# A change to a kernel

A Trainium2 kernel in Tile. Each change is traced through the code before it is run; then its result is given, and at the end why.

## The inputs

The reference program's inputs, by name, type and shape:

~~~text
x: float32 [6250, 128]
src: int32 [206250]
dst: int32 [206250]
edge_attr_96: float32 [206250, 96]
L0_gnn_W1l: float32 [128, 128]
L0_gnn_b1l: float32 [128]
L0_gnn_W1r: float32 [128, 128]
L0_gnn_b1r: float32 [128]
L0_gnn_a1: float32 [4, 32]
L0_gnn_c1: float32 [128]
L0_gnn_g1: float32 [128]
L0_gnn_be1: float32 [128]
L0_gnn_W2l: float32 [128, 128]
L0_gnn_b2l: float32 [128]
L0_gnn_W2r: float32 [128, 128]
L0_gnn_b2r: float32 [128]
L0_gnn_a2: float32 [4, 32]
L0_gnn_c2: float32 [128]
L0_gnn_g2: float32 [128]
L0_gnn_be2: float32 [128]
L0_gnn_W3l: float32 [128, 128]
L0_gnn_b3l: float32 [128]
L0_gnn_W3r: float32 [128, 128]
L0_gnn_b3r: float32 [128]
L0_gnn_a3: float32 [1, 128]
L0_gnn_c3: float32 [128]
L0_gnn_g3: float32 [128]
L0_gnn_be3: float32 [128]
L1_gnn_u: float32 [64, 64]
L1_gnn_W1: float32 [288, 256]
L1_gnn_b1: float32 [256]
L1_gnn_gamma: float32 [256]
L1_gnn_beta: float32 [256]
L1_gnn_W2: float32 [256, 128]
L1_gnn_b2: float32 [128]
~~~

## The kernel

This version passes the check below. Parts that the changes do not touch are left out, as marked.

~~~python
from contextlib import ExitStack
import concourse.bass as bass
import concourse.tile as tile
from concourse import bass_isa, mybir
from concourse.bass import ds
from concourse.masks import make_identity
from concourse._compat import with_exitstack
F32 = mybir.dt.float32
BF16 = mybir.dt.bfloat16
I32 = mybir.dt.int32
AF = mybir.ActivationFunctionType
ALU = mybir.AluOpType
AX = mybir.AxisListType
ET = mybir.EngineType
PSUM = bass.MemoryType.PSUM
DRAM = bass.MemoryType.DRAM
P = 128
N, E, F, FE = 6250, 206250, 128, 96
NB = (N + P - 1) // P
NPAD = NB * P
BIG = 1.0e30
EPS = 1e-5
HEADS = (4, 4, 1)
WB = 3
NW = NB // WB
WBLK = tuple(range(w * WB, (w + 1) * WB if w + 1 < NW else NB) for w in range(NW))
SW = 1 + NW
KR = (48, 31, 29, 28, 27, 26, 24, 24, 23, 23, 22, 22, 22, 21, 21, 21, 20, 20, 20, 20, 19, 19, 19, 18, 18,
# ... lines 29 to 32 left out
KMAX = max(KD)
# ... lines 34 to 38 left out
XM = F + HEADS[0]
LW = tuple(2 * F + H for H in HEADS)
CW_ = KR[0] + NW
RW = LW[0] + F + CW_
EP = CH * XM // FE
ES = 4 * F // FE
# ... lines 45 to 47 left out
TPW = P + max(LW)
ORDER = [b for i in range(1, 25) for b in (NB - i, i)]
# ... lines 50 to 58 left out
def gnn_kernel(ctx: ExitStack, tc: tile.TileContext, t, out):
    nc = tc.nc
    const = ctx.enter_context(tc.tile_pool(name="const", bufs=1))
    dram = ctx.enter_context(tc.tile_pool(name="dram", bufs=1, space=DRAM))
    ident = const.tile([P, P], F32, name="ident")
    make_identity(nc, ident)
    ones = const.tile([1, P], F32, name="ones")
    nc.vector.memset(ones, 1.0)
    epst = const.tile([P, 1], F32, name="epst")
    nc.vector.memset(epst, EPS)
    io_row = const.tile([P, P], F32, name="io_row")
    nc.gpsimd.iota(io_row, pattern=[[1, P]], base=0, channel_multiplier=0,
                   allow_small_or_imprecise_dtypes=True)
# ... lines 72 to 100 stand in the diff
    ohd = dram.tile([NPAD, NB * P], BF16, name="ohd")
    pkd = dram.tile([NB * NW, P], BF16, name="pkd")
    hd = dram.tile([P, 2, NPAD], F32, name="hd")
    xp = dram.tile([NPAD, F], F32, name="xp")
    fin_x = dram.tile([NPAD, F], F32, name="fin_x")
    fin_e = dram.tile([NPAD, FE], F32, name="fin_e")
    def rows(d, b):
        return d[b * P:(b + 1) * P, :]
    def moments(pool, v):
        s6 = pool.tile([P, 6], F32, name="s6")
        nc.vector.bn_stats(s6, v)
        s2 = pool.tile([P, 2], F32, name="s2")
        nc.vector.bn_aggr(s2, s6)
        sd = pool.tile([P, 1], F32, name="sd")
        nc.scalar.activation(sd, s2[:, 1:2], AF.Sqrt, bias=epst)
        return s2, sd
    def scaled(pool, o, v, mom):
        s2, sd = mom
        nc.vector.reciprocal(sd, sd)
        nc.vector.tensor_scalar(o, v, s2[:, 0:1], sd, op0=ALU.subtract, op1=ALU.mult)
    def normed(pool, o, v):
        scaled(pool, o, v, moments(pool, v))
    padneg = const.tile([P, 1], F32, name="padneg")
    nc.vector.tensor_scalar(padneg, io_node[:, 0:1], float(N - (NB - 1) * P), -BIG, op0=ALU.is_ge, op1=ALU.mult)
    def products(pool, pp, l, h, b):
        L = LW[l]
        tp = pp.tile([P, TPW], F32, name="tp")
        pt, pl = tp[:, :P], tp[:, P:P + L]
        nc.tensor.transpose(pt, h, ident)
# ... lines 130 to 136 stand in the diff
            nc.vector.tensor_scalar(lin[:, 2 * F:], lin[:, 2 * F:], padneg, None, op0=ALU.add)
        return lin
    ids_i = const.tile([P, NB], I32, name="ids_i")
    degs = const.tile([P, NB], F32, name="degs")
    first = const.tile([P, NB], F32, name="first")
    nfast = const.tile([P, 1], I32, name="nfast")
    with tc.tile_pool(name="pre", bufs=1) as rp, tc.tile_pool(name="prew", bufs=2) as rw, \
            tc.tile_pool(name="n0", bufs=3) as np0, tc.tile_pool(name="n0p", bufs=2, space=PSUM) as npp, \
            tc.tile_pool(name="prep", bufs=1, space=PSUM) as pp:
        def first_sources(b):
# ... lines 147 to 151 left out
            lin = products(np0, npp, 0, h, b)
            nc.sync.dma_start(out=rows(xl[0], b), in_=lin[:, F:])
            nc.sync.dma_start(out=rows(rec, b)[:, :LW[0]], in_=lin)
            nc.sync.dma_start(out=rows(rec, b)[:, LW[0]:LW[0] + F], in_=h)
# ... lines 156 to 165 left out
        nc.sync.dma_start(out=trow_i[:, NT - 1:], in_=t["dst"][(NT - 1) * P:(NT - 1) * P + 1].unsqueeze(0))
# ... lines 167 to 169 left out
        for c in range(0, NT, 512):
            w = min(512, NT - c)
            pb = pp.tile([P, 512], F32, name="tot", bufs=2)
            nc.tensor.matmul(pb[:, :w], lhsT=ones, rhs=trow[:, c:c + w], start=True, stop=True)
            nc.vector.tensor_copy(tb[:, c:c + w], pb[:, :w])
        PP = 125
        W = E // PP
        d2 = rp.tile([PP, W + 1], I32, name="d2")
        nc.scalar.dma_start(out=d2[:, :W], in_=t["dst"].rearrange("(p w) -> p w", p=PP))
        nc.vector.memset(d2[:, W:], N)
        nc.scalar.dma_start(out=d2[:PP - 1, W:], in_=t["dst"].rearrange("(p w) -> p w", p=PP)[1:, 0:1])
        bad = rp.tile([P, 4], F32, name="bad")
        nc.vector.memset(bad, 0.0)
        falls = rp.tile([PP, W], BF16, name="falls")
        nc.vector.tensor_tensor(falls, d2[:, 1:], d2[:, :W], op=ALU.is_lt)
        nc.vector.tensor_reduce(bad[:PP, 0:1], falls, AX.X, ALU.max)
# ... lines 186 to 194 left out
        UQ = 7
        NQB = NB // UQ
        srcw = rp.tile([P, NB, KMAX], I32, name="srcw")
        for q in range(NQB):
            qs = slice(q * UQ, (q + 1) * UQ)
            for b in range(q * UQ, (q + 1) * UQ):
                junk = rw.tile([P, NT], BF16, name="junk")
                nc.scalar.activation(junk, tb, AF.Sign, bias=edge[:, b:b + 1], scale=-1.0,
                                     accum_out=c1[:, b:b + 1])
            nc.vector.tensor_scalar(off[:, qs], c1[:, qs], float(P // 2), float((NT - 2) * (P // 2)),
                                    op0=ALU.mult, op1=ALU.add)
# ... lines 206 to 208 left out
            for j in range(UQ):
                b = q * UQ + j
                nc.gpsimd.indirect_dma_start(
                    out=win[:, j, :], out_offset=None, in_=t["dst"].unsqueeze(1),
                    in_offset=bass.IndirectOffsetOnAxis(ap=off_i[:, b:b + 1], axis=0))
            less = rw.tile([P, UQ, P], F32, name="less")
            nc.vector.tensor_tensor(less, win, io_node[:, qs].unsqueeze(2).to_broadcast([P, UQ, P]),
                                    op=ALU.is_lt)
            nc.vector.tensor_reduce(rs[:, qs], less, AX.X, ALU.add)
# ... lines 218 to 220 left out
            for b in range(q * UQ, (q + 1) * UQ):
                nc.gpsimd.indirect_dma_start(
                    out=srcw[:, b, :], out_offset=None, in_=t["src"].unsqueeze(1),
# ... lines 224 to 226 left out
        nc.vector.tensor_copy(nxt2[:, P - 1:], ident[:, 0:1])
        sh = rp.tile([P, P], F32, name="sh")
        nc.vector.memset(sh, 0.0)
        nc.vector.tensor_copy(sh[:, :P - 1], ident[:, 1:])
        pn = pp.tile([P, NB], F32, name="pn")
# ... lines 232 to 259 left out
        for q in range(NQB):
# ... lines 261 to 277 left out
            rest = rw.tile([P, UQ, 2, KMAX], F32, name="rest")
            lst = rw.tile([P, UQ, KR[0]], F32, name="lst")
# ... lines 280 to 345 left out
            before = pp.tile([P, BW], F32, name="before")
# ... lines 347 to 360 left out
        for q in range(NQB):
# ... lines 362 to 366 left out
            nc.vector.tensor_tensor(ohi, io_row[:, :NB].unsqueeze(1).to_broadcast([P, UQ, NB]),
                                    rhi[:, qs].unsqueeze(2).to_broadcast([P, UQ, NB]), op=ALU.is_equal)
            vals = rw.tile([P, UQ, 4, NB], F32, name="vals")
            for v, x in enumerate((io_node, rs, dg, res)):
                nc.vector.tensor_mul(vals[:, :, v, :], ohi, x[:, qs].unsqueeze(2).to_broadcast([P, UQ, NB]))
# ... lines 372 to 379 left out
        nc.vector.tensor_reduce(bad[:, 1:2], over, AX.X, ALU.add)
        nc.vector.tensor_tensor(over, degs, kd, op=ALU.is_gt)
        nc.vector.tensor_reduce(bad[:, 3:4], over, AX.X, ALU.add)
# ... lines 383 to 385 left out
        nc.vector.tensor_reduce(bad[:, 2:3], over, AX.X, ALU.add)
        pbad = pp.tile([P, 4], F32, name="pn")
        nc.tensor.matmul(pbad, lhsT=onesq, rhs=bad, start=True, stop=True)
        nbad = rp.tile([P, 1], F32, name="nbad")
        nc.vector.tensor_reduce(nbad, pbad, AX.X, ALU.add)
        nc.vector.tensor_scalar(nbad, nbad, 0.5, None, op0=ALU.is_lt)
        nc.vector.tensor_copy(nfast, nbad)
    def mlp_weights(fin):
# ... lines 394 to 396 left out
        w1e = fin.tile([FE, HID], F32, name="w1e")
        nc.sync.dma_start(out=w1e, in_=t["mW1"][F:F + FE, :])
        w1u = fin.tile([64, HID], F32, name="w1u")
        nc.sync.dma_start(out=w1u, in_=t["mW1"][F + FE:, :])
# ... lines 401 to 403 left out
        for k, v in enumerate(("mb1", "gamma", "beta")):
            nc.scalar.dma_start(out=cols[:, k, :], in_=t[v].rearrange("(k p) -> p k", p=P))
        u0 = fin.tile([64, 1], F32, name="u0")
        nc.scalar.dma_start(out=u0, in_=t["u"][0, :].unsqueeze(1))
        ub = fin.tile([P, 2], F32, name="ub")
        return w1x, w1e, w1u, w2, cols, u0, ub
    def batch_norm(pool, k, stats, cols):
        mv = pool.tile([P, 2], F32, name="mv")
        nc.vector.bn_aggr(mv, stats.rearrange("p c s -> p (c s)"))
        sg = pool.tile([P, 2], F32, name=f"sg{k}")
        nc.scalar.activation(sg[:, 0:1], mv[:, 1:2], AF.Sqrt, bias=epst)
# ... lines 415 to 419 left out
    def put_rows(dst, group, ids, src):
        put = nc.gpsimd.indirect_dma_start(
            out=dst, out_offset=bass.IndirectOffsetOnAxis(ap=ids, axis=0), in_=src, in_offset=None)
        tc.declare_no_dep(put.ins, group=group, reason="rows of different nodes")
        tc.add_to_no_dep_group(group, put.ins)
    sres = const.tile([P, ROFF[-1]], I32, name="sres")
    negh = const.tile([P, NB, NW], F32, name="negh")
    class Pools:
        def __init__(self, s, tag, spaces):
            for name, bufs, space in spaces:
                kw = {"space": PSUM} if space else {}
                setattr(self, name, s.enter_context(tc.tile_pool(name=tag + name, bufs=bufs, **kw)))
    class Block:
        def __init__(self, k, l, b):
            self.k, self.l, self.b = k, l, b
            self.H, self.X, self.R = HEADS[l], F + HEADS[l], KR[b]
            self.K1 = SW + self.R
# ... lines 437 to 439 left out
        def begin(self):
            k, l, b = self.k, self.l, self.b
            self.ga = k.ga.tile([P, SW, self.X], F32, name="ga", padded_shape=[P, SW, XM])
            if l:
                self.xrs = k.wk.tile([P, F], F32, name="xrs")
                nc.sync.dma_start(out=self.xrs, in_=rows(ox[l], b)[:, :F])
                nc.sync.dma_start(out=self.ga[:, 0, :], in_=rows(ox[l], b)[:, F:])
            else:
                self.xrs = self.rc[:, :F]
                nc.scalar.copy(self.ga[:, 0, :], self.rc[:, F:LW[0]])
        def gather(self):
            b = self.b
            self.g = []
            for c, n in self.tiles:
                g = self.k.big.tile([P, n * self.X], F32, name="g", padded_shape=[P, CH * XM])
# ... lines 455 to 460 left out
                self.g.append(g)
            parts = list(zip(self.g, self.tiles))
            if len(parts) == 1:
                g, (c, n) = parts[0]
                m = n // 2
                parts = [(g[:, :m, :], (c, m)), (g[:, m:, :], (c + m, n - m))]
            self.parts = [(self.ga, (0, SW))] + parts
        def targets(self):
            H = self.H
# ... lines 470 to 476 stand in the diff
            k, X = self.k, self.X
            for w0 in range(ws.start, ws.stop, 3):
                n = min(3, ws.stop - w0)
                pg = k.pg.tile([P, 3, X], F32, name="pg", padded_shape=[P, 3, XM])
                for w in range(w0, w0 + n):
                    todo = [(j, i) for j in range(len(WBLK[w])) for i in range(3)]
                    for j, i in todo:
                        o = j * NW + w if j < WB else WB * NW + j - WB
                        nc.tensor.matmul(pg[:, w - w0, :], lhsT=oh[:, o, :], rhs=tab[:, WBLK[w][j], i, :],
                                         start=(j, i) == todo[0], stop=(j, i) == todo[-1])
                nc.scalar.copy(self.ga[:, 1 + w0:1 + w0 + n, :], pg[:, :n, :])
        def logits(self, cst, which):
            H, lg = self.H, self.lg
            for g, (c, n) in self.parts[which]:
                cs = slice(c, c + n)
                z = self.k.one.tile([P, n, F], F32, name="z", padded_shape=[P, SW, F])
                nc.vector.tensor_add(z, g[:, :, :F], self.xrb.unsqueeze(1).to_broadcast([P, n, F]))
                nc.vector.scalar_tensor_tensor(
                    z, z, 0.0, cst[:, 0, :].unsqueeze(1).to_broadcast([P, n, F]), op0=ALU.max, op1=ALU.mult)
                nc.vector.tensor_reduce(lg[:, cs, :], z.rearrange("p k (h c) -> p k h c", h=H), AX.X, ALU.add)
                nc.vector.scalar_tensor_tensor(lg[:, cs, :], g[:, :, F:], 0.25, lg[:, cs, :],
                                               op0=ALU.mult, op1=ALU.add)
        def weights(self):
            H, K1, lg, b = self.H, self.K1, self.lg, self.b
            nc.vector.tensor_add(lg[:, 1:SW, :], lg[:, 1:SW, :],
                                 negh[:, b, :].unsqueeze(2).to_broadcast([P, NW, H]))
            m = self.k.wk.tile([P, H], F32, name="m")
            nc.vector.tensor_reduce(m, lg.rearrange("p k h -> p h k"), AX.X, ALU.max)
            nc.vector.tensor_sub(lg, lg, m.unsqueeze(1).to_broadcast([P, K1, H]))
# ... lines 506 to 512 stand in the diff
            for g, (c, n) in [(self.ga, (0, SW))] + list(zip(self.g, self.tiles)):
                gh = g[:, :, :F].rearrange("p k (h c) -> p k h c", h=H)
                nc.vector.tensor_mul(
                    gh, gh, lg[:, c:c + n, :].unsqueeze(3).to_broadcast([P, n, H, F // H]))
                for i in range(0, n, 4):
# ... lines 518 to 523 stand in the diff
            k, H = self.k, self.H
            self.o = o = k.wk3.tile([P, F], F32, name="o")
            nc.vector.tensor_reduce(o, self.acc.rearrange("p s c -> p c s"), AX.X, ALU.add)
            oh_ = o.rearrange("p (h c) -> p h c", h=H)
            nc.vector.tensor_mul(oh_, oh_, self.den.unsqueeze(2).to_broadcast([P, H, F // H]))
            nc.vector.tensor_add(o, o, cst[:, 1, :])
            self.mom = moments(k.wk3, o)
        def output(self, cst):
            o = self.o
            scaled(self.k.wk3, o, o, self.mom)
            nc.vector.tensor_mul(o, o, cst[:, 2, :])
            nc.vector.tensor_add(o, o, cst[:, 3, :])
            nc.vector.tensor_scalar(o, o, 0.0, None, op0=ALU.max)
        def products(self):
            l, b = self.l + 1, self.b
            self.lin = products(self.k.wk3, self.k.pt, l, self.o, b)
            nc.sync.dma_start(out=rows(ox[l], b), in_=self.lin)
        def put(self):
            l, b = self.l + 1, self.b
            nc.gpsimd.indirect_dma_start(
                out=xl[l], out_offset=bass.IndirectOffsetOnAxis(ap=ids_i[:, b:b + 1], axis=0),
                in_=self.lin[:, F:], in_offset=None)
# ... lines 546 to 552 stand in the diff
            nc.gpsimd.iota(lanes, pattern=[[P, len(WBLK[-1])]], base=-256, channel_multiplier=1,
                           allow_small_or_imprecise_dtypes=True)
            def record(c):
                c.rc = k.rcp.tile([P, RW], F32, name="rc")
                nc.gpsimd.indirect_dma_start(
                    out=c.rc, out_offset=None, in_=rec,
                    in_offset=bass.IndirectOffsetOnAxis(ap=ids_i[:, c.b:c.b + 1], axis=0))
            def unpack(c):
                b, o = c.b, LW[0] + F
                nc.sync.dma_start(out=rows(xp, b), in_=c.rc[:, LW[0]:o])
                nc.scalar.copy(sres[:, ROFF[b]:ROFF[b + 1]], c.rc[:, o:o + KR[b]])
                c.pk = c.rc[:, o + KR[0]:]
                tp = k.pt.tile([P, TPW], F32, name="tp")
# ... lines 566 to 574 stand in the diff
                for j in range(WB):
                    nc.vector.tensor_scalar(oh[:, j * NW:(j + 1) * NW, :], c.pr, lanes[:, j:j + 1], None,
                                            op0=ALU.is_equal)
                for j in range(WB, len(WBLK[-1])):
                    nc.vector.tensor_scalar(oh[:, WB * NW + j - WB, :], c.pr[:, NW - 1, :], lanes[:, j:j + 1],
                                            None, op0=ALU.is_equal)
                nc.sync.dma_start(out=rows(ohd, c.b), in_=oh.rearrange("p j d -> p (j d)"))
                c.oh = oh
            def one_hot_load(c):
                c.oh = k.ohp.tile([P, NB, P], BF16, name="oh")
                nc.sync.dma_start(out=c.oh.rearrange("p j d -> p (j d)"), in_=rows(ohd, c.b))
# ... lines 586 to 595 left out
            for i in range(NE):
                nc.vector.tensor_scalar(est_i[:, i, :], est, float(i * EP), None, op0=ALU.add)
# ... lines 598 to 604 left out
            class Edges:
                def __init__(self, b):
                    self.b = b
                def load(self):
                    self.ea = []
                    for i, o in enumerate(range(0, KD[self.b], EP)):
                        n = min(EP, KD[self.b] - o)
                        ea = k.big.tile([P, n * FE], F32, name="g", padded_shape=[P, CH * XM])
                        ea = ea.rearrange("p (k f) -> p k f", f=FE)
# ... lines 614 to 616 left out
                        self.ea.append((o, n, ea))
                def mask(self, v):
                    b, K = self.b, KD[self.b]
                    vs = k.wk.tile([P, KMAX], F32, name="v")
                    nc.vector.tensor_scalar(vs[:, :K], io_k[:, :K], elo[:, b:b + 1], None, op0=ALU.is_ge)
                    nc.vector.scalar_tensor_tensor(vs[:, :K], io_k[:, :K], ehi[:, b:b + 1], vs[:, :K],
                                                   op0=ALU.is_lt, op1=ALU.mult)
                    nc.scalar.copy(v[:, :K], vs[:, :K])
                    self.v = v
                def sums(self):
                    K = KD[self.b]
                    acc = k.pa.tile([P, 4 * F], F32, name="acc")
                    self.acc = acc[:, :ES * FE].rearrange("p (s f) -> p s f", f=FE)
                    for o, n, ea in self.ea:
                        nc.vector.tensor_mul(ea, ea, self.v[:, o:o + n].unsqueeze(2).to_broadcast([P, n, FE]))
                        for i in range(0, n, ES):
                            r = min(ES, n - i)
                            nc.tensor.matmul(self.acc[:, :r, :], lhsT=ident, rhs=ea[:, i:i + r, :],
                                             start=o + i == 0, stop=o + i + r == K)
                def mean(self):
                    b = self.b
                    es = k.wk.tile([P, FE], F32, name="es")
                    nc.vector.tensor_reduce(es, self.acc.rearrange("p s f -> p f s"), AX.X, ALU.add)
                    nc.vector.tensor_scalar(es, es, rdeg[:, b:b + 1], None, op0=ALU.mult)
                    nc.sync.dma_start(out=rows(fin_e, b), in_=es)
            edges = [Edges(b) for b in ORDER]
            def constants(l):
                cst = k.pc.tile([P, 4, F], F32, name="cst")
                for i, v in enumerate((attb[l], cbc[l], gbc[l], bebc[l])):
                    nc.scalar.copy(cst[:, i, :], v)
                return cst
            def table(l, c):
                X = F + HEADS[l]
                tab = one.tile([P, NB, 3, X], BF16, name="tab", padded_shape=[P, NB, 3, XM])
                done = 0
                for q in range(0, NB, TL):
                    m = min(TL, NB - q)
                    tf = k.big.tile([P, m * X], F32, name="g", padded_shape=[P, CH * XM])
                    tf = tf.rearrange("p (b f) -> p b f", b=m)
                    nc.sync.dma_start(out=tf, in_=xl[l][q * P:(q + m) * P, :].rearrange("(b p) f -> p b f", p=P))
                    for p in range(0, m, TS):
                        u = min(TS, m - p)
                        x = tf[:, p:p + u, :]
                        for i in range(3):
                            part = tab[:, q + p:q + p + u, i, :]
                            nc.scalar.copy(part, x)
                            if i < 2:
                                nc.vector.tensor_sub(x, x, part)
                        n = NW if q + p + u == NB else (q + p + u) // WB
                        n -= (n - done) % 3 if n < NW else 0
# ... lines 667 to 670 left out
            def layer(l, between, end):
                cst = constants(l)
                blocks = [Block(k, l, b) for b in ORDER]
                def at(i):
                    return blocks[i] if i < NB else None
                if l == 0:
                    for c in blocks[:4]:
                        record(c)
                    for c in blocks[:3]:
                        unpack(c)
                    for c in blocks[:2]:
                        one_hots(c)
                else:
                    for c in blocks[:2]:
                        one_hot_load(c)
                for c in blocks[:2]:
                    c.begin()
                blocks[0].gather()
                tab = table(l, blocks[0])
                for c in blocks[:2]:
                    c.targets()
                blocks[0].logits(cst, slice(1, None))
                blocks[0].logits(cst, slice(0, 1))
                blocks[1].windows(tab, blocks[1].oh, range(0, NW))
                if l == 0:
                    one_hots(blocks[2])
# ... lines 697 to 706 stand in the diff
                        if at(i + 4):
                            record(at(i + 4))
                        if n3:
# ... lines 710 to 749 stand in the diff
                k.rcp = rcp
                layer(0, lambda c: None, lambda c: None)
            with tc.manual_schedule():
                layer(1, lambda c: None, lambda c: None)
            fin = s.enter_context(tc.tile_pool(name="slf", bufs=1))
            w1x, w1e, w1u, w2, cols, u0, ub = mlp_weights(fin)
            tu = k.pt.tile([P, TPW], F32, name="tp")
            for i in range(2):
                nc.tensor.matmul(tu[:, i:i + 1], lhsT=w1u[:, i * P:(i + 1) * P], rhs=u0, start=True, stop=True)
            nc.vector.tensor_add(ub, tu[:, :2], cols[:, 0, :])
# ... lines 760 to 797 stand in the diff
                cs = slice(b0 * P, (b0 + m) * P)
                hT = k.big.tile([P, 8 * P], F32, name="g", padded_shape=[P, CH * XM])
                hT = hT.rearrange("p (k n) -> p k n", k=2)
                nc.scalar.dma_start(out=hT[:, :, :m * P], in_=hd[:, :, cs])
                for i in range(2):
                    nc.scalar.activation(hT[:, i, :m * P], hT[:, i, :m * P], AF.Relu, bias=sg[i][:, 1:2],
                                         scale=sg[i][:, 0:1])
                po = k.pp.tile([P, 4 * F], F32, name="q")
                po = po.rearrange("p (s c) -> p s c", s=4)
# ... lines 807 to 810 left out
                y = k.wk3.tile([P, 4, F], F32, name="y")
                nc.sync.dma_start(out=y[:, :m, :], in_=fin_x[cs, :].rearrange("(b p) f -> p b f", p=P))
                nc.vector.tensor_add(y[:, :m, :], po[:, :m, :], y[:, :m, :])
                s6 = k.wk3.tile([P, 4, 6], F32, name="s6y")
                s2 = k.wk3.tile([P, 4, 2], F32, name="s2y")
                for j in range(m):
                    nc.vector.bn_stats(s6[:, j, :], y[:, j, :])
                    nc.vector.bn_aggr(s2[:, j, :], s6[:, j, :])
                sd = k.wk3.tile([P, 4], F32, name="sdy")
                nc.scalar.activation(sd[:, :m], s2[:, :m, 1], AF.Sqrt, bias=epst)
# ... lines 821 to 827 left out
    def general_path():
        s0 = ExitStack()
        gen = s0.enter_context(tc.tile_pool(name="gen", bufs=1))
# ... lines 831 to 841 left out
        for l, H in enumerate(HEADS):
            W = F // H
# ... lines 844 to 846 left out
            for h in range(H):
                nc.scalar.dma_start(out=ac[h * W:(h + 1) * W, h:h + 1],
                                    in_=a[h * W:(h + 1) * W].unsqueeze(1))
            ar = gen.tile([P, H, P], F32, name=f"attr{l}")
            nc.vector.tensor_copy(ar, ac.unsqueeze(2).to_broadcast([P, H, P]))
            attc.append(ac)
            attr.append(ar)
        starts0 = gen.tile([P, NB], F32, name="starts0")
        nrounds = gen.tile([P, 1], I32, name="nrounds")
        with tc.tile_pool(name="rng", bufs=1) as rp, tc.tile_pool(name="rngw", bufs=2) as rw:
            PP = 125
            W = E // PP
            d2 = rp.tile([PP, W], I32, name="d2")
            nc.sync.dma_start(out=d2, in_=t["dst"].rearrange("(p w) -> p w", p=PP))
            bi = rp.tile([PP, W], I32, name="bi")
            nc.vector.tensor_scalar(bi, d2, 7, None, op0=ALU.arith_shift_right)
            bf = rp.tile([PP, W], F32, name="bf")
            nc.vector.tensor_copy(bf, bi)
            up = rp.tile([PP, W], F32, name="up")
            nc.gpsimd.iota(up, pattern=[[1, W]], base=1, channel_multiplier=W,
                           allow_small_or_imprecise_dtypes=True)
            dn = rp.tile([PP, W], F32, name="dn")
            nc.vector.tensor_scalar(dn, up, -1.0, float(E + 1), op0=ALU.mult, op1=ALU.add)
            mx = rp.tile([P, 2, NB], F32, name="mx")
            nc.vector.memset(mx, 0.0)
            for b in range(NB):
                eq = rw.tile([PP, W], F32, name="eq")
                nc.vector.tensor_scalar(eq, bf, float(b), None, op0=ALU.is_equal)
                junk = rw.tile([PP, W], F32, name="junk")
# ... lines 876 to 882 left out
            nc.vector.tensor_scalar(starts0, ends[:, 1, :], -1.0, float(E), op0=ALU.mult, op1=ALU.add)
# ... lines 884 to 887 left out
            nc.vector.tensor_reduce(lm, ln, AX.X, ALU.max)
# ... lines 889 to 893 left out
            nc.vector.tensor_reduce(rr, kc, AX.X, ALU.add)
# ... lines 895 to 898 left out
        state = [dram.tile([NPAD, F + 2 * H], F32, name=f"state{l}") for l, H in enumerate(HEADS)]
        esum = dram.tile([NPAD, 1 + FE], F32, name="esum")
        def gat_out(pool, l, b):
            H = HEADS[l]
            st = pool.tile([P, F + 2 * H], F32, name="st_in")
            nc.sync.dma_start(out=st, in_=rows(state[l], b))
# ... lines 905 to 907 left out
            nc.vector.tensor_mul(o.rearrange("p (h c) -> p h c", h=H),
                                 st[:, :F].rearrange("p (h c) -> p h c", h=H),
                                 rd.unsqueeze(2).to_broadcast([P, H, F // H]))
            nc.vector.tensor_add(o, o, cbc[l])
            normed(pool, o, o)
            nc.vector.tensor_mul(o, o, gbc[l])
            nc.vector.tensor_add(o, o, bebc[l])
            nc.scalar.activation(o, o, AF.Relu)
            return o
        def node_pass(l):
            H = HEADS[l]
            with tc.tile_pool(name=f"np{l}", bufs=3) as pool, \
                    tc.tile_pool(name=f"npp{l}", bufs=2, space=PSUM) as pp:
                for b in range(NB):
                    if l == 0:
# ... lines 923 to 926 left out
                        nc.sync.dma_start(out=h[:n, :], in_=t["x"][b * P:b * P + n, :])
                        es = pool.tile([P, 1 + FE], F32, name="es")
                        nc.gpsimd.memset(es, 0.0)
                        nc.scalar.dma_start(out=rows(esum, b), in_=es)
                    else:
                        h = gat_out(pool, l - 1, b)
                    pt = pp.tile([P, P], F32, name="pt")
                    nc.tensor.transpose(pt, h, ident)
                    hT = pool.tile([P, P], F32, name="hT")
# ... lines 936 to 942 stand in the diff
                    nc.vector.tensor_copy(st[:, :F], lin[:, F:])
                    nc.vector.memset(st[:, F:F + H], 1.0)
                    z = pool.tile([P, F], F32, name="z")
                    nc.vector.tensor_add(z, lin[:, :F], lin[:, F:])
                    nc.vector.scalar_tensor_tensor(z, z, 0.2, z, op0=ALU.mult, op1=ALU.max)
                    nc.vector.tensor_mul(z, z, attb[l])
                    nc.vector.tensor_reduce(st[:, F + H:], z.rearrange("p (h c) -> p h c", h=H),
                                            AX.X, ALU.add)
                    nc.sync.dma_start(out=rows(gxl[l], b), in_=lin[:, F:])
                    nc.sync.dma_start(out=rows(gxr[l], b), in_=lin[:, :F])
                    nc.scalar.dma_start(out=rows(state[l], b), in_=st)
        def edge_pass(l):
            H = HEADS[l]
            first = l == 0
            W = F // H
            XW = F + H + (1 + FE if first else 0)
            starts = gen.tile([P, NB], F32, name=f"cur_starts{l}")
            nc.vector.tensor_copy(starts, starts0)
            rounds = nc.values_load(
                nrounds[0:1, 0:1], min_val=1, max_val=RMAX,
                skip_runtime_bounds_check_because="a count of at least one, and at most RMAX compares")
            with tc.For_i(0, rounds, 1):
# ... lines 965 to 969 left out
                nc.vector.tensor_scalar(starts, starts, float(C), None, op0=ALU.add)
                with tc.For_i(0, NI, 1) as i, ExitStack() as s:
                    big = s.enter_context(tc.tile_pool(name=f"big{l}", bufs=2))
                    one = s.enter_context(tc.tile_pool(name=f"one{l}", bufs=1))
                    wk = s.enter_context(tc.tile_pool(name=f"wk{l}", bufs=2))
                    ps2 = s.enter_context(tc.tile_pool(name=f"ps2{l}", bufs=2, space=PSUM))
                    ps1 = s.enter_context(tc.tile_pool(name=f"ps1{l}", bufs=1, space=PSUM))
# ... lines 977 to 983 left out
                    if first:
                        eas = one.tile([P, UB, 1 + FE], F32, name="eas")
                        nc.scalar.dma_start(out=eas, in_=esum[blk, :].rearrange("(j p) f -> p j f", p=P))
                    for j in range(UB):
# ... lines 988 to 990 left out
                        sidx = wk.tile([P, G], I32, name="sidx")
                        nc.sync.dma_start(out=sidx, in_=t["src"][ds(e0, C)].rearrange("(p g) -> p g", p=P))
                        dcol = wk.tile([P, G], I32, name="dcol")
                        nc.sync.dma_start(out=dcol, in_=t["dst"][ds(e0, C)].rearrange("(p g) -> p g", p=P))
                        drow = big.tile([P, C], I32, name="drow")
                        nc.sync.dma_start(out=drow, in_=t["dst"][ds(e0, C)].partition_broadcast(P))
# ... lines 997 to 1001 left out
                        rel = wk.tile([P, G], F32, name="rel")
                        nc.vector.tensor_scalar(rel, io_col, cur[:, 0, j:j + 1], 16384.0,
                                                op0=ALU.is_lt, op1=ALU.mult)
                        dr = wk.tile([P, G], F32, name="dr")
# ... lines 1006 to 1008 left out
                        mx = wk.tile([P, H, NQ], F32, name="mx")
                        lc = ps1.tile([P, G, H], F32, name="lc")
                        dv = drow.rearrange("n (p g) -> n g p", g=G)
                        for q in range(NQ):
                            gs = slice(q * QT, (q + 1) * QT)
# ... lines 1014 to 1019 left out
                            neg = wk.tile([P, QT * P], F32, name="neg")
                            nc.scalar.activation(neg, onT[:, gs, :].rearrange("n g p -> n (g p)"), AF.Identity,
                                                 bias=negbig, scale=BIG)
# ... lines 1023 to 1026 left out
                            for g in range(QT):
                                nc.tensor.matmul(zp[:, g * P:(g + 1) * P], lhsT=xv[:, q * QT + g, :F], rhs=ident,
                                                 start=False, stop=g == QT - 1)
                            zs = wk.tile([P, QT * P], F32, name="zs")
# ... lines 1031 to 1035 left out
                            for h in range(H):
                                lr = ps2.tile([P, QT * P], F32, name="lr")
                                nc.tensor.matmul(lr, lhsT=attr[l][:, h, :], rhs=zs, start=True, stop=True)
                                junk = wk.tile([P, QT * P], F32, name="junk")
                                nc.vector.tensor_tensor_reduce(
                                    out=junk, in0=lr, in1=neg, scale=1.0, scalar=-BIG, op0=ALU.add,
                                    op1=ALU.max, accum_out=mx[:, h, q:q + 1])
                        mo = st[:, j, F + H:]
                        mn = wk.tile([P, H], F32, name="mn")
# ... lines 1045 to 1061 left out
                            on = wk.tile([P, QT, P], F32, name="on")
# ... lines 1063 to 1082 left out
        with tc.tile_pool(name="go", bufs=3) as pool:
            for b in range(NB):
# ... lines 1085 to 1093 left out
                es = pool.tile([P, 1 + FE], F32, name="es_in")
# ... lines 1095 to 1101 left out
    def general_mlp(s):
        fin = s.enter_context(tc.tile_pool(name="fin", bufs=1))
        wf = s.enter_context(tc.tile_pool(name="wf", bufs=3))
        pf = s.enter_context(tc.tile_pool(name="pf", bufs=2, space=PSUM))
        w1x, w1e, w1u, w2, cols, u0, ub = mlp_weights(fin)
# ... lines 1107 to 1112 left out
        GB = 7
# ... lines 1114 to 1116 left out
        for q in range(NB // GB):
            nc.sync.dma_start(out=x1[:, q * GB:(q + 1) * GB, :],
                              in_=fin_x[q * GB * P:(q + 1) * GB * P, :].rearrange("(b p) f -> p b f", p=P))
            es = wf.tile([P, GB, FE], F32, name="es_in")
            nc.scalar.dma_start(out=es,
                                in_=fin_e[q * GB * P:(q + 1) * GB * P, :].rearrange("(b p) f -> p b f", p=P))
            for j in range(GB):
                b = q * GB + j
                pt = pf.tile([P, P], F32, name="pt")
# ... lines 1126 to 1130 left out
        CW = 512
        NC = (N + CW - 1) // CW
        hT = fin.tile([P, 2, NPAD], F32, name="hT")
        stats = fin.tile([P, 2, NC, 6], F32, name="stats")
        for k in range(2):
            ks = slice(k * P, (k + 1) * P)
            for c in range(NC):
                ns = slice(c * CW, min((c + 1) * CW, N))
                w = ns.stop - ns.start
                ph = pf.tile([P, CW], F32, name="ph")
# ... lines 1141 to 1151 left out
            po = pf.tile([P, F], F32, name="pt")
# ... lines 1153 to 1194 left out
~~~

## The check

Each version is built for the chip and then run in the instruction-level simulator with its race detector on. The run must end, and the outputs must be finite and agree with the reference within bounds. A version can fail by a data race, a semaphore race, a deadlock, NaN or inf, wrong values, a read of memory that it has not written, or a refusal by the build. The simulator fills memory that was never written with NaN and refuses most reads of bytes that still belong to an earlier tile. Tile gives a tile its slot at its first write; tiles of one tag take their slots in the order in which the code first writes them, while other ready work may be reordered; a deadlock over slots is found when the kernel is built. The race detector takes semaphore waits and drains, with what follows from them, as order. Queue order serves between TensorE's matmuls and transposes, except in the row-tile case below; on another engine it does not order a compute instruction's write after an earlier compute instruction's read, whatever the distance. It also counts as data races, when nothing orders them, two engines on one PSUM bank and 32-partition quadrant, reads included; two matmuls from different row tiles of one tiling mode into one bank and quadrant; and two Pool instructions in which different Q7 cores both read or both write the same 16 partitions, the cores being counted from each operand's start partition. A wait on an engine's compute instruction covers its earlier compute instructions. Most reads of SBUF or PSUM bytes last written under another tensor's name are refused, padding included.

## Change 1, to the kernel above

~~~diff
--- before.py
+++ after.py
@@ -72,29 +72,42 @@
     io_node = const.tile([P, NB], F32, name="io_node")
     nc.gpsimd.iota(io_node, pattern=[[P, NB]], base=0, channel_multiplier=1,
                    allow_small_or_imprecise_dtypes=True)
-    wcat, brow, attb, cbc, gbc, bebc = ([] for _ in range(6))
-    for l, H in enumerate(HEADS):
-        k = str(l + 1)
-        w = const.tile([P, LW[l]], F32, name=f"wcat{l}")
-        nc.sync.dma_start(out=w[:, :F], in_=t["W" + k + "r"])
-        nc.sync.dma_start(out=w[:, F:2 * F], in_=t["W" + k + "l"])
-        b = const.tile([1, LW[l]], F32, name=f"brow{l}")
-        nc.scalar.dma_start(out=b[:, :F], in_=t["b" + k + "r"].unsqueeze(0))
-        nc.scalar.dma_start(out=b[:, F:2 * F], in_=t["b" + k + "l"].unsqueeze(0))
-        a = t["a" + k].rearrange("h c -> (h c)")
-        ab = const.tile([P, F], F32, name=f"attb{l}")
-        nc.sync.dma_start(out=ab, in_=a.partition_broadcast(P))
-        for m, u in ((P, w), (1, b)):
-            z = const.tile([P, F], F32, name="watt")
-            nc.vector.tensor_mul(z[:m], u[:, F:2 * F], ab[:m])
-            nc.vector.tensor_reduce(u[:, 2 * F:], z[:m].rearrange("p (h c) -> p h c", h=H), AX.X, ALU.add)
-        vs = []
-        for v in ("c", "g", "be"):
-            vb = const.tile([P, F], F32, name=f"{v}bc{l}")
-            nc.sync.dma_start(out=vb, in_=t[v + k].partition_broadcast(P))
-            vs.append(vb)
-        for lst, x in zip((wcat, brow, attb, cbc, gbc, bebc), (w, b, ab, *vs)):
-            lst.append(x)
+    bparts = []
+    ones3 = const.tile([3, P], BF16, name="ones3")
+    nc.vector.memset(ones3, 1.0)
+    wcat, attb, cbc, gbc, bebc = ([] for _ in range(5))
+    with tc.tile_pool(name="tmp", bufs=1) as tmp:
+        for l, H in enumerate(HEADS):
+            k = str(l + 1)
+            w = const.tile([P, LW[l]], F32, name=f"wcat{l}")
+            nc.sync.dma_start(out=w[:, :F], in_=t["W" + k + "r"])
+            nc.sync.dma_start(out=w[:, F:2 * F], in_=t["W" + k + "l"])
+            b = tmp.tile([1, LW[l]], F32, name="brow", padded_shape=[1, LW[0]])
+            nc.scalar.dma_start(out=b[:, :F], in_=t["b" + k + "r"].unsqueeze(0))
+            nc.scalar.dma_start(out=b[:, F:2 * F], in_=t["b" + k + "l"].unsqueeze(0))
+            a = t["a" + k].rearrange("h c -> (h c)")
+            ab = const.tile([P, F], F32, name=f"attb{l}")
+            nc.sync.dma_start(out=ab, in_=a.partition_broadcast(P))
+            for m, u in ((P, w), (1, b)):
+                z = tmp.tile([P, F], F32, name="watt")
+                nc.vector.tensor_mul(z[:m], u[:, F:2 * F], ab[:m])
+                nc.vector.tensor_reduce(u[:, 2 * F:], z[:m].rearrange("p (h c) -> p h c", h=H), AX.X, ALU.add)
+            vs = []
+            for v in ("c", "g", "be"):
+                vb = const.tile([P, F], F32, name=f"{v}bc{l}")
+                nc.sync.dma_start(out=vb, in_=t[v + k].partition_broadcast(P))
+                vs.append(vb)
+            b3 = const.tile([3, LW[l]], BF16, name=f"b3{l}")
+            for i in range(3):
+                part = tmp.tile([1, LW[0]], BF16, name="bpart")
+                nc.vector.tensor_copy(part[:, :LW[l]], b if i == 0 else rest[:, :LW[l]])
+                nc.sync.dma_start(out=b3[i:i + 1, :], in_=part[:, :LW[l]])
+                if i < 2:
+                    rest = tmp.tile([1, LW[0]], F32, name="brest") if i == 0 else rest
+                    nc.vector.tensor_sub(rest[:, :LW[l]], b if i == 0 else rest[:, :LW[l]], part[:, :LW[l]])
+            bparts.append(b3)
+            for lst, x in zip((wcat, attb, cbc, gbc, bebc), (w, ab, *vs)):
+                lst.append(x)
     xl = [dram.tile([NPAD, F + H], F32, name=f"xl{l}") for l, H in enumerate(HEADS)]
     rec = dram.tile([NPAD, RW], F32, name="rec")
     ox = [None] + [dram.tile([NPAD, LW[l]], F32, name=f"ox{l}") for l in (1, 2)]
@@ -130,7 +143,7 @@
         hT = pool.tile([P, P], F32, name="hT")
         nc.scalar.copy(hT, pt)
         nc.tensor.matmul(pl, lhsT=hT, rhs=wcat[l], start=True, stop=False)
-        nc.tensor.matmul(pl, lhsT=ones, rhs=brow[l], start=False, stop=True)
+        nc.tensor.matmul(pl, lhsT=ones3, rhs=bparts[l], start=False, stop=True)
         lin = pool.tile([P, L], F32, name="lin", padded_shape=[P, max(LW)])
         nc.scalar.copy(lin, pl)
         if b == NB - 1:
@@ -470,7 +483,6 @@
             q = self.k.pp.tile([P, 512], F32, name="q")
             self.xrb = q[:, :F]
             self.lg = q[:, F:F + self.K1 * H].rearrange("p (k h) -> p k h", h=H)
-            self.den = q[:, 436:436 + H]
             self.v = q[:, 440:440 + KMAX]
             nc.scalar.copy(self.xrb, self.xrs)
         def windows(self, tab, oh, ws):
@@ -506,7 +518,7 @@
             nc.vector.tensor_scalar(lg, lg, -1000.0, None, op0=ALU.max)
             nc.scalar.activation(lg, lg, AF.Exp, scale=0.8)
         def weigh(self):
-            H, K1, lg, den = self.H, self.K1, self.lg, self.den
+            H, K1, lg = self.H, self.K1, self.lg
             nc.vector.tensor_scalar(lg[:, 0, :], lg[:, 0, :], 2.0, None, op0=ALU.mult)
             acc = self.k.pa.tile([P, 4 * F], F32, name="acc")
             self.acc = acc.rearrange("p (s c) -> p s c", s=4)
@@ -518,6 +530,7 @@
                     r = min(4, n - i)
                     nc.tensor.matmul(self.acc[:, :r, :], lhsT=ident, rhs=g[:, i:i + r, :F],
                                      start=c + i == 0, stop=c + i + r == K1)
+            self.den = den = self.k.wk.tile([P, H], F32, name="den")
             nc.vector.tensor_reduce(den, lg.rearrange("p k h -> p h k"), AX.X, ALU.add)
             nc.vector.reciprocal(den, den)
         def combine(self, cst):
@@ -546,7 +559,7 @@
     def slots_path():
         with ExitStack() as s:
             k = Pools(s, "sl", (("one", 1, 0), ("ga", 3, 0), ("big", 6, 0), ("wk", 2, 0), ("wk3", 3, 0),
-                                ("ohp", 2, 0), ("pa", 1, 1), ("pt", 2, 1), ("pp", 2, 1), ("pc", 1, 1),
+                                ("ohp", 2, 0), ("pa", 2, 1), ("pt", 1, 1), ("pp", 2, 1), ("pc", 1, 1),
                                 ("pg", 2, 1)))
             one = k.one
             lanes = one.tile([P, len(WBLK[-1])], F32, name="lanes")
@@ -566,9 +579,9 @@
                 nc.tensor.transpose(tp[:NW, :P], c.pk, ident)
                 pkt = k.wk.tile([NW, P], BF16, name="pkt")
                 nc.scalar.copy(pkt, tp[:NW, :P])
-                nc.scalar.dma_start(out=pkd[b * NW:(b + 1) * NW, :], in_=pkt)
+                nc.sync.dma_start(out=pkd[b * NW:(b + 1) * NW, :], in_=pkt)
                 c.pr = k.wk.tile([P, NW, P], BF16, name="pr")
-                nc.scalar.dma_start(out=c.pr, in_=pkd[b * NW:(b + 1) * NW, :].partition_broadcast(P))
+                nc.sync.dma_start(out=c.pr, in_=pkd[b * NW:(b + 1) * NW, :].partition_broadcast(P))
             def one_hots(c):
                 nc.vector.tensor_scalar(negh[:, c.b, :], c.pk, -500.0, -BIG, op0=ALU.is_lt, op1=ALU.mult)
                 oh = k.ohp.tile([P, NB, P], BF16, name="oh")
@@ -697,10 +710,10 @@
                 else:
                     one_hot_load(blocks[2])
                 blocks[1].gather()
-                for i in range(NB):
-                    c, n1, n2, n3 = blocks[i], at(i + 1), at(i + 2), at(i + 3)
+                ed = None
+                for i in range(NB + 1):
+                    c0, c, n1, n2, n3 = at(i - 1) if i else None, at(i), at(i + 1), at(i + 2), at(i + 3)
                     step = l * NB + i
-                    ed = edges[step // 3] if step % 3 == 1 else None
                     if n2:
                         n2.begin()
                     if l == 0:
@@ -710,40 +723,44 @@
                             unpack(n3)
                     elif n3:
                         one_hot_load(n3)
+                    if l < 2 and i > 1:
+                        blocks[i - 2].put()
                     if n2:
                         n2.gather()
-                    if l < 2 and i:
-                        blocks[i - 1].put()
-                    if step % 3 == 0:
+                    if c and step % 3 == 0:
                         edges[step // 3].load()
-                    c.weights()
+                    if c:
+                        c.weights()
+                    if c0:
+                        c0.combine(cst)
                     if n2:
                         n2.windows(tab, n2.oh, range(0, WH))
                     if n1:
                         n1.logits(cst, slice(0, 1))
-                    c.weigh()
                     if ed:
-                        ed.mask(c.v)
+                        ed.mean()
+                        ed = None
+                    if c0:
+                        c0.output(cst)
+                        if l < 2:
+                            c0.products()
+                        between(c0)
+                    if c:
+                        c.weigh()
+                    if n2:
+                        n2.targets()
+                    if c0:
+                        end(c0)
                     if n1:
-                        n1.logits(cst, slice(1, 2))
+                        n1.logits(cst, slice(1, None))
                     if n2:
                         n2.windows(tab, n2.oh, range(WH, NW))
-                    c.combine(cst)
-                    if ed:
+                    if c and step % 3 == 1:
+                        ed = edges[step // 3]
+                        ed.mask((n1 or c).v)
                         ed.sums()
-                    if n1:
-                        n1.logits(cst, slice(2, None))
-                    c.output(cst)
-                    if l < 2:
-                        c.products()
-                    between(c)
-                    if n2:
-                        n2.targets()
-                    if ed:
-                        ed.mean()
                     if l == 0 and n3:
                         one_hots(n3)
-                    end(c)
                 if l < 2:
                     blocks[-1].put()
             with tc.tile_pool(name="slrc", bufs=4) as rcp, tc.manual_schedule():
@@ -760,38 +777,39 @@
             b2b = fin.tile([P, F], F32, name="b2b")
             nc.sync.dma_start(out=b2b, in_=t["mb2"].partition_broadcast(P))
             stats = fin.tile([P, 2, NB, 6], F32, name="stats")
-            def hidden(c):
+            def residual(c):
                 b, o = c.b, c.o
                 xb = k.wk.tile([P, F], F32, name="xb")
                 nc.sync.dma_start(out=xb, in_=rows(xp, b))
-                es = k.wk.tile([P, FE], F32, name="es_in")
-                nc.sync.dma_start(out=es, in_=rows(fin_e, b))
+                c.es = k.wk.tile([P, FE], F32, name="es_in")
+                nc.sync.dma_start(out=c.es, in_=rows(fin_e, b))
                 nc.vector.tensor_add(o, o, xb)
-                normed(k.wk3, o, o)
+                c.mom = moments(k.wk3, o)
+            def hidden(c):
+                b, o = c.b, c.o
+                scaled(k.wk3, o, o, c.mom)
                 tp = k.pt.tile([P, TPW], F32, name="tp")
                 nc.tensor.transpose(tp[:, :P], o, ident)
-                nc.tensor.transpose(tp[:FE, P:2 * P], es, ident)
+                nc.tensor.transpose(tp[:FE, P:2 * P], c.es, ident)
                 xT = k.wk.tile([P, P], F32, name="xT")
                 nc.scalar.copy(xT, tp[:, :P])
                 eT = k.wk.tile([FE, P], F32, name="eT")
                 nc.scalar.copy(eT, tp[:FE, P:2 * P])
                 nc.vector.tensor_add(o, o, b2b)
-                nc.scalar.dma_start(out=rows(fin_x, b), in_=o)
+                nc.sync.dma_start(out=rows(fin_x, b), in_=o)
                 ph = k.pt.tile([P, TPW], F32, name="tp")
-                c.h = k.wk.tile([P, 2, P], F32, name="h")
+                h = k.wk.tile([P, 2, P], F32, name="h")
                 for i in range(2):
                     ks = slice(i * P, (i + 1) * P)
                     nc.tensor.matmul(ph[:, ks], lhsT=w1x[:, ks], rhs=xT, start=True, stop=False)
                     nc.tensor.matmul(ph[:, ks], lhsT=w1e[:, ks], rhs=eT, start=False, stop=True)
-                    nc.scalar.activation(c.h[:, i, :], ph[:, ks], AF.Identity, bias=ub[:, i:i + 1])
-            def hidden_stats(c):
-                b = c.b
+                    nc.scalar.activation(h[:, i, :], ph[:, ks], AF.Identity, bias=ub[:, i:i + 1])
                 n = min(P, N - b * P)
                 for i in range(2):
-                    nc.vector.bn_stats(stats[:, i, b, :], c.h[:, i, :n])
-                nc.sync.dma_start(out=hd[:, :, b * P:(b + 1) * P], in_=c.h)
+                    nc.vector.bn_stats(stats[:, i, b, :], h[:, i, :n])
+                nc.sync.dma_start(out=hd[:, :, b * P:(b + 1) * P], in_=h)
             with tc.manual_schedule():
-                layer(2, hidden, hidden_stats)
+                layer(2, residual, hidden)
             sg = [batch_norm(k.wk, i, stats[:, i, :, :], cols) for i in range(2)]
             for b0 in range(0, NB, 4):
                 m = min(4, NB - b0)
@@ -936,7 +954,7 @@
                     nc.scalar.copy(hT, pt)
                     pl = pp.tile([P, 2 * F], F32, name="pl")
                     nc.tensor.matmul(pl, lhsT=hT, rhs=wcat[l][:, :2 * F], start=True, stop=False)
-                    nc.tensor.matmul(pl, lhsT=ones, rhs=brow[l][:, :2 * F], start=False, stop=True)
+                    nc.tensor.matmul(pl, lhsT=ones3, rhs=bparts[l][:, :2 * F], start=False, stop=True)
                     lin = pool.tile([P, 2 * F], F32, name="lin")
                     nc.scalar.copy(lin, pl)
                     st = pool.tile([P, F + 2 * H], F32, name="st")
~~~

### Trace

1. Hunks in order.
   - Setup: `brow` (fp32 in `const`) becomes a temporary in pool `tmp`. It is split into three bf16 rows `b3{l}` [3, LW], with new `ones3` [3,128] and temporaries `bpart`, `brest`, `watt`.
   - `products` and `node_pass`: the bias matmul takes `ones3` and `bparts`.
   - `targets`, `weigh`: `den` moves from PSUM `q` to SBUF pool `wk`.
   - Pools: `pa` 1 to 2, `pt` 2 to 1.
   - `unpack`: both `pkd` DMAs move from scalar to sync.
   - Loop: `NB + 1` trips, `combine`/`output`/`products` and `put` one trip later, `targets` and the edge work moved.
   - Layer 2: `hidden` is split into `residual` and `hidden`, and `hidden_stats` is folded in.

2. Setup, layer 0, LW = 260. `b` gets [0:128] and [128:256] by DMA and [256:260] by the reduce, so all 260 values are written. At i=0 `part` = bf16(b), the DMA fills `b3` row 0, and `rest` = b - part. At i=1 `part` = bf16(rest), row 1, and `rest` is reduced in place. At i=2 row 2 is filled. All three rows exist before a matmul reads them. `bpart` has one slot; its readers are the DMA and the subtraction, both before the next tile's first write in the code. For layer 2, LW = 257 and every access is cut to 257, so no padding is read.

3. Is the new matmul legal and accurate? Both operands are bf16, K=3 at partition 0, N at most 260, output fp32. It joins a group opened by an fp32 matmul; accumulation is fp32 in PSUM. Three bf16 parts carry about 24 bits, and the sum with ones restores the bias. A DMA may write partition 1 or 2. `ones` remains for the `pb` matmul. General path: `bparts[l][:, :2 * F]` is [3,256] against `pl` [128,256]. This closes.

4. PSUM count: 2 (`pa`) + 1 (`pt`) + 2 (`pp`) + 1 (`pc`) + 2 (`pg`) = 8 banks. `tp` is 388 fp32 and `cst` 512, each within a bank. `const` loses three rows of about 1 KiB and `watt`, gains three of about 0.5 KiB and `ones3`; the space sum needs no more.

5. `pt` with one slot: can `ph` wait for `tp` for ever in `hidden`? `tp` is written by two transposes and read by the `xT` and `eT` copies. The first matmul into `ph` comes after those copies and needs both anyway. `products` uses one tile for transpose and matmul. `unpack` reads its tile at once. `tu` is read by the add before layer 2. No two are needed together.

6. `pa` with two slots. Trip i=1 of layer 0 (step 1): `combine(block 0)` reads A0, then `weigh(block 1)` takes A1, then `sums` takes E0. Trip 2: `combine(block 1)` frees A1, `mean` frees E0, then `weigh(block 2)` opens. At most two are live. Step 97 (layer 1, i=48): A48 and E32; trip 49 runs `combine` and `mean`, and no `weigh` follows.

7. `pp`: at trip i the tiles of c and n1 are live. `n2.targets()` needs a third unless c's is done. c's last reads are the multiplies and the `den` reduce in `weigh`, which stands just before. Then who owns `v`? `ed.mask((n1 or c).v)` writes n1's tile, live until the next trip. At step 97 n1 is None and c's tile is used; n2 is None too, so no `targets` takes it. Columns 440 onward do not meet `lg`, which ends at 128 + 65·4 = 388. `den` out of `q` leaves no reader at 436.

8. `den` in `wk`, two slots: written in `weigh` at trip i, read in `combine` at i+1 before the next `weigh`. The multiply with `o` now has two SBUF inputs starting at partition 0, which is legal. In `weigh`, `lg` is unchanged between the multiply and the reduce, so the sum is the same.

9. Indices. Trip 0: c0 None. Trip 2: `put` of block 0, whose `lin` came from `products` in trip 1. Trip 49: c None, `put` of block 47, then `blocks[-1].put()` gives 48. All 49 are put before the next layer's table. `load` is guarded by c, so step 49 in layer 0's extra trip does not load twice. Layer 0 loads edge 16 at step 48; layer 1 sums it at step 49, trip 0, and takes its mean in trip 1.

10. Is `fin_e` written before `residual` reads it? Edge j's mean stands at step 3j+2; block j's residual at step 99+j. For j=48, 146 against 147; for j=47, 143 against 146. The last case is the tightest and still ahead in code order, so the DRAM dependency is recorded.

11. `big`: at `gather(n2)` the tiles of c, n1, n2 and perhaps an edge are live. `load` still stands before `c.weigh()` and `sums` after it, so a Pool wait for a slot may end at c's `weigh`. Does anything before that `weigh` need a later Pool instruction? `unpack(n3)` needs a record issued in the previous trip, ahead of that trip's gather; `put` of i-2 needs an earlier `products`. None of `combine`, `output`, `residual` or `windows(n2)` needs a later Pool transfer. No cycle. The number of tiles per block is in lines left out, but the live set at each gather and load matches the old one.

12. Sync queue in the prologue: three `unpack` calls with two `pr` slots. The third `pr` DMA stalls sync until DVE finishes `one_hots(block 0)`. That DVE work reads `pr` 0, `pk` and `lanes`, and writes a free `oh` slot; its own DMA to `ohd` comes later on sync and `pr` does not need it. The stall ends. The `pkd` read follows its write on the same queue; the Trainium skill ("DMA: Bandwidth & Descriptors") says that queue order does not order landing, so the completion wait is needed, and Tile records it through the `pkd` tile.

13. Other lifetimes. `ga`, three slots: c, n1, n2, with c0's freed by the last trip's `weigh`. `oh`, two slots: n2 and n3, n1's windows being complete. `rc`, four slots: blocks i+2 to i+4. `xrs`: n1's was read by `targets` a trip earlier. `o`, `c.es`, `xb` and `c.mom` live within one trip; `c.mom` is replaced only after `output` has used the old one. `cst` serves trip 49 before the next layer writes it.

14. Forecast: no fault is found. The riskiest new access is `combine` reading `acc` one trip after its matmuls, beside the edge accumulator; the second `pa` slot and the place of `combine` and `mean` before `weigh` close it. What remains is a slot cycle through lines left out.

Verdict before the run: it passes the check (chance of passing: 86 in 100).

### Result

The version passed the check. It also gave the right result on a Trainium2 chip.

## Why change 1 passed

A near version deadlocked:

~~~text
DeadlockException: Deadlock detected!
Tile cst_18633 (needed by I-18634, InstTensorCopy from kernel.py::659) is waiting for a slot of tag 'cst' (without tag= or offset=, a tile's tag is its name) of pool 'slpc' (bufs=1); all of that tag's slots are held by cst_3008.
Tile q_4111 (needed by I-4112, InstTensorCopy from kernel.py::487) is waiting for a slot of tag 'q' (without tag= or offset=, a tile's tag is its name) of pool 'slpp' (bufs=2); all of that tag's slots are held by q_3327, q_3772.
[cut]
~~~

From that version to this one:

~~~diff
--- before.py
+++ after.py
@@ -758,5 +758,5 @@
                     if c and step % 3 == 1:
                         ed = edges[step // 3]
-                        ed.mask(c.v)
+                        ed.mask((n1 or c).v)
                         ed.sums()
                     if l == 0 and n3:
~~~

The riskiest place is the `pp` pool: `("pp", 2, 1)` gives tag `q` two slots, and `n2.targets()` takes one for a new block in the middle of the trip, while n1's tile stays live. That works only if c's tile has had its last access, or if that access can still be reached while the new one waits. `c.weigh()`, just before, makes the last read of `lg`, and `den` no longer sits in `q`.

The edge mask is the other user. It comes after `n2.targets()` and writes a `v` column range of some block's `q`. `ed.mask((n1 or c).v)` borrows n1's tile, which stays live until its own `weigh` next trip. Only when n1 is None, at step 97, is c's tile used, and then n2 is None too, so no `targets` stands before the mask in that trip.

The near version wrote `ed.mask(c.v)`. At trip 1, c's tile was still owed a later access when the new one asked for a slot: three live tiles, two slots. The message says `q_4111` waits while `q_3327` and `q_3772` hold both; these are likely blocks 3, 1 and 2. Its `I-4112` is likely the `nc.scalar.copy(self.xrb, self.xrs)` in `targets`. The `cst_18633` line likely follows: layer 0 never finished, so `cst_3008` was never released. The rule that slots are granted in code order of first write comes from the check's text; that they are freed after the last access fits the message.

The trace in hindsight. The forecast was right, and step 7 decided it: it asked who owns `v` and closed it with `(n1 or c).v`. Two steps give a false reason, and neither changes the verdict. Step 5 says that the first matmul into `ph` needs both copies; it reads only `xT`, the second matmul reads `eT`, and the wait for the `eT` copy comes from the single `pt` slot, which is harmless because that copy does not need `ph`. Step 9 says the guard by c means "step 49 in layer 0's extra trip does not load twice"; 49 % 3 is 1, so the load condition `step % 3 == 0` is not met there anyway. The guard on the load acts at layer 2's extra trip, step 147, where it stops `edges[49]`; at step 49 it is the guard on `sums` that matters. The pass settles the open doubt of steps 11 and 14 about `big`, which rested on left-out gather lines, as far as slots go.

To carry over. When a loop is re-pipelined so that a tile's new allocation moves earlier, check every borrowed slice of the old tile, such as scratch columns used by another task, for an access that comes after the new first write.
